# A change to a kernel

A Trainium2 kernel in raw Bass. Each change is traced through the code before it is run; then its result is given, and at the end why.

## The inputs

From the reference program:

~~~python
kernel_name = 'mk_gnn_ffn_d1_gnn_r8_32ab7c'
~~~

The reference program's inputs, by name, type and shape:

~~~text
x: float32 [12500, 256]
src: int32 [212500]
dst: int32 [212500]
L0_gnn_W_layer: float32 [256, 256]
L0_gnn_b_layer: float32 [256]
L0_gnn_w_a1: float32 [1, 256]
L0_gnn_b_a1: float32 [1]
L0_gnn_w_a2: float32 [1, 256]
L0_gnn_b_a2: float32 [1]
L0_ffn_W_gat: float32 [256, 16]
L0_ffn_att_src: float32 [4, 4]
L0_ffn_att_dst: float32 [4, 4]
L0_ffn_b_gat: float32 [16]
L0_ffn_ln_gamma: float32 [16]
L0_ffn_ln_beta: float32 [16]
L0_ffn_W1: float32 [4, 256, 512]
L0_ffn_b1: float32 [4, 512]
L0_ffn_W2: float32 [4, 512, 256]
L0_ffn_b2: float32 [4, 256]
L0_ffn_edge_index: int32 [2, 131072]
~~~

## The kernel

This version passes the check below. Parts that the changes do not touch are left out, as marked.

~~~python
from contextlib import ExitStack, contextmanager
import numpy as np
import concourse.bass as bass
from concourse import mybir
FP32 = mybir.dt.float32
I32 = mybir.dt.int32
BF16 = mybir.dt.bfloat16
ALU = mybir.AluOpType
ACT = mybir.ActivationFunctionType
AX = mybir.AxisListType
P = 128
NODES = 12500
D = 256
TILES = -(-NODES // P)
PADDED = TILES * P
LAST = NODES - (TILES - 1) * P
W = 2048
HEADER_PARTS = 125
HEADERS = NODES // HEADER_PARTS
EXPERTS, HEADS, HID = 4, 4, 512
HE = HEADS * EXPERTS
EPS = 1e-5
BIG = 1e30
TAG = 0x20000000
TAG_FLOAT = float(np.array([TAG], np.int32).view(np.float32)[0])
LOW = (1 << 14) - 1
PAD_ROW = PADDED - 1
GW_IN = 24
ROW = D + 1
U = 16
class Graph:
    def __init__(self, edges):
        self.edges = edges
        self.tiles = -(-(edges + NODES) // P)
        self.cols = 16 * -(-self.tiles // 16)
        self.steps = U * -(-(self.tiles + TILES - 1) // U)
        self.jj = -(-(self.cols + TILES) // P)
        self.q = self.jj * P
GNN = Graph(212500)
GATE_EDGES = 131072
GATE_TILES = -(-(GATE_EDGES + NODES) // P)
GC = 66
GATE_CHUNKS = GATE_TILES // GC
assert GATE_CHUNKS * GC == GATE_TILES
BATCH = 6
BATCHES = GC // BATCH
CH = 20
ITEMS = 18
FIRST_AT = 23
GATE_RING = 4
GROUPS = TILES // 2
SLOTS = GROUPS * EXPERTS
SUMS_AT = FIRST_AT + GATE_CHUNKS * ITEMS
HALF = W // 2
MIX_RING = 9
C = 29
CHUNKS = GNN.steps // C
assert CHUNKS * C == GNN.steps and CHUNKS % 2 == 0
PAIRS_FIRST, PAIRS_BETWEEN = 14, 4
BANKS = 3
HOTS, AHEAD = 4, 2
SORT_AT = (3, 8, 13, 18, 23)
POINTS = len(SORT_AT)
class Tally:
    def __init__(self, sem, start=0):
        self.sem, self.base, self.local = sem, start, 0
        self.made = 0
    def add(self, ins, k=1):
        ins.then_inc(self.sem, k)
        return self.pass_by(k)
    def pass_by(self, k=1):
        self.local += k
        self.made += k
        return self.n
    @property
    def n(self):
        return self.base + self.local
@contextmanager
def loop(eng, count, *tallies):
    starts, made = [t.n for t, _ in tallies], [t.made for t, _ in tallies]
    with eng.Fori(0, count) as i:
        for (t, per), s in zip(tallies, starts):
            t.base, t.local = s + i * per, 0
        yield i
    for (t, per), s, m in zip(tallies, starts, made):
        assert t.made - m == per, (t.made - m, per)
        t.base, t.local, t.made = s + count * per, 0, m + count * per
def halves(v, j):
    x = v.rearrange("p (x b l) -> p x b l", b=2, l=1 << j)
    return x[:, :, 0, :], x[:, :, 1, :]
# ... lines 91 to 103 left out
def sort_asks():
    at, n = [], 59
    for m in range(7):
        at += [n, n + 2 + m]
        n += 14 + m
    return at + [n + 1, n + 15, n + 36]
def gate_turn_buffers():
    c, order = (45 + 11) % 2, []
# ... lines 112 to 124 left out
MIX_LOADS_AT = (SUMS_AT + 12) // 2
SQRT_AT = (SUMS_AT + 7) // 2
TOP_AT = (SUMS_AT + 12) // 2
MIX_FROM = (SUMS_AT + 14) // 2 + 1
def mixed_by(n):
    return max(0, min((n - MIX_FROM + 1) * 3 // 2, GROUPS - 12))
def gate_item(position):
    c, k = divmod(position - FIRST_AT, ITEMS)
    return (c, k) if 0 <= c < GATE_CHUNKS else (None, position - SUMS_AT)
def program(nc, a, out, consts):
    ctx = ExitStack()
    with ctx:
        def sb(name, shape, dt=FP32):
            return ctx.enter_context(nc.sbuf_tensor(name, shape, dt))
        def sem(name):
            return ctx.enter_context(nc.semaphore(name))
        def dram(name, shape, dt=FP32):
            return nc.dram_tensor(name, shape, dt, kind="Internal").ap()
# ... lines 143 to 148 left out
        MEM = sb("MEM", [P, 30720 + 17552])
        R1, WK = MEM[:, 0:30720], MEM[:, 30720:]
        FK = sb("FK", [P, 1280])
        FI = sb("FI", [P, 1280])
        S, E, A = WK[:, 0:4112], WK[:, 4112:11792], WK[:, 11792:17552]
        sort_bufs = [WK[:, 1920 + i * W:1920 + (i + 1) * W] for i in range(2)]
        spare = WK[:, 6016:7040]
        XR = R1[:, 0:TILES * D].rearrange("p (t d) -> p t d", d=D)
        ACC = R1[:, 0:TILES * ROW].rearrange("p (t d) -> p t d", d=ROW)
        FREE = TILES * ROW
        rings = [v.rearrange("p (s w) -> p s w", w=ROW) for v in
                 (WK[:, 7040:7040 + C * ROW], MEM[:, FREE:FREE + C * ROW])]
        KS = MEM[:, FREE + 3914:FREE + 3914 + GNN.q]
        GI = WK[:, 14496:14496 + GNN.q]
        RV = WK[:, 16416:16416 + GNN.q // 2].bitcast(BF16)
# ... lines 164 to 175 left out
        hot = sb("hot", [P, HOTS, P])
        block_row = sb("block_row", [1, 2, C], I32)
        chain = sb("chain", [2, 2, C + 1])
        resets = sb("resets", [2, C])
        brought = sb("brought", [C, 4])
        ps = ctx.enter_context(nc.psum_tensor("ps", [P, 8 * 512], FP32))
        nb = R1[:, FREE:]
        xn = [nb[:, s * 256:(s + 1) * 256] for s in range(2)]
        xT = [nb[:, 512 + s * 256:768 + s * 256] for s in range(2)]
        lin = [nb[:, 1024 + s * 258:1024 + (s + 1) * 258] for s in range(2)]
        w_nat = nb[:, 1540:2052].rearrange("p (k d) -> p k d", k=2)
        wa = nb[:, 2052:2056].rearrange("p (k w) -> p k w", k=2)
        bcol = nb[:, 2056:2062].rearrange("p (k r) -> p k r", k=2)
        ba = nb[0:3, 2062:2064]
        proj = nb[:, 2400:2916].rearrange("p (k n) -> p k n", k=2)
        bias_row = nb[0:3, 2916:3174]
        bias_cut = [nb[0:3, 3180 + i * 129:3180 + (i + 1) * 129].bitcast(BF16) for i in range(4)]
        bias_parts = bias_cut[3]
        bn = WK[:, 7040:7040 + 6 * TILES].rearrange("p (t s) -> p t s", s=6)
        psT = [ps[:, 2048 + s * 512:2048 + s * 512 + 256] for s in range(2)]
        psL = [ps[:, 3072 + s * 512:3072 + s * 512 + 258] for s in range(2)]
        consts_in, w_in = sem("consts_in"), sem("w_in")
        x_in = [sem(f"x_in{c}") for c in range(7)]
        filled, keys_in = sem("filled"), sem("keys_in")
        dve_done, to_turn, turned = sem("dve_done"), sem("to_turn"), sem("turned")
        stat_ready, std_ready = sem("stat_ready"), sem("std_ready")
        bias_spread = sem("bias_spread")
        prep_turned, prep_copied, proj_ready = sem("prep_turned"), sem("prep_copied"), sem("proj_ready")
        xn_ready, xn_turned, xT_ready = sem("xn_ready"), sem("xn_turned"), sem("xT_ready")
        lin_ready, lin_copied = sem("lin_ready"), sem("lin_copied")
        rows_out = [sem(f"rows_out{s}") for s in range(2)]
        idx_ready, gate_idx_ready = sem("idx_ready"), sem("gate_idx_ready")
        headers_made = sem("headers_made")
        rows_landed = [sem(f"rows_landed{s}") for s in range(2)]
        maxima_ready, blocks_out = sem("maxima_ready"), sem("blocks_out")
        marks_made, block_row_in = sem("marks_made"), [sem(f"block_row_in{s}") for s in range(2)]
        marks_turned, marks_taken = sem("marks_turned"), sem("marks_taken")
        firsts_ready, scores_turned = sem("firsts_ready"), sem("scores_turned")
        resets_turned, resets_kept = sem("resets_turned"), sem("resets_kept")
        lasts_ready, lasts_turned, chain_ready = sem("lasts_ready"), sem("lasts_turned"), sem("chain_ready")
        chain_turned, falls_ready, weights_turned = sem("chain_turned"), sem("falls_ready"), sem("weights_turned")
        apart, edge_rows, ones_set = sem("apart"), sem("edge_rows"), sem("ones_set")
        falls_turned = sem("falls_turned")
        weights_kept, falls_kept = sem("weights_kept"), sem("falls_kept")
        hot_ready, summed, added = sem("hot_ready"), sem("summed"), sem("added")
        residual_in = [sem(f"residual_in{s}") for s in range(2)]
        residual_last = sem("residual_last")
        residual_used, x1_out = sem("residual_used"), sem("x1_out")
        gate_w_in, gate_w_ready = sem("gate_w_in"), sem("gate_w_ready")
        norm_ready, norm_turned, xT7_ready = sem("norm_ready"), sem("norm_turned"), sem("xT7_ready")
        table_summed, table_ready = sem("table_summed"), sem("table_ready")
        xT7_out, table_out = ([sem(f"{n}{s}") for s in range(2)] for n in ("xT7_out", "table_out"))
        weights_in = sem("weights_in")
        xe_in = [sem(f"xe_in{s}") for s in range(2)]
        hid_ready, gelu_done = sem("hid_ready"), sem("gelu_done")
        y_ready, y_copied = sem("y_ready"), sem("y_copied")
        y_out = [sem(f"y_out{s}") for s in range(4)]
        exp_ready, exp_done = sem("exp_ready"), sem("exp_done")
        gate_landed = [sem(f"gate_landed{s}") for s in range(GATE_RING)]
        flags_turned, flags_taken = sem("flags_turned"), sem("flags_taken")
        edge_scores_turned, sources_kept = sem("edge_scores_turned"), sem("sources_kept")
        ends_ready, ends_turned, chains_ready = sem("ends_ready"), sem("ends_turned"), sem("chains_ready")
        chains_turned, shares_ready, shares_done = sem("chains_turned"), sem("shares_ready"), sem("shares_done")
        shares_turned, shares_kept = sem("shares_turned"), sem("shares_kept")
        join_ready, join_turned, join_taken = sem("join_ready"), sem("join_turned"), sem("join_taken")
        parts_ready, plain_ready, agg_ready, agg_added = (sem(n) for n in (
            "parts_ready", "plain_ready", "agg_ready", "agg_added"))
        sums_ready, sums_taken = sem("sums_ready"), sem("sums_taken")
        var_ready, std_made, top_ready, top_done = (sem(n) for n in ("var_ready", "std_made", "top_ready", "top_done"))
        gates_need = sem("gates_need")
        fin_in = [sem(f"fin_in{s}") for s in range(MIX_RING)]
        fin_ready = sem("fin_ready")
        fin_out = [sem(f"fin_out{s}") for s in range(MIX_RING)]
        block = ctx.enter_context(nc.Block())
        NP2 = TILES // 2
        FT = FI[0:C, :]
        EB, FSB, T1, AD, MF = (FT[:, 130 * i:130 * (i + 1)] for i in range(5))
        VM = FT[:, 650:908].rearrange("p (v n) -> p v n", v=2)
        EX = FT[:, 910:1039]
        weights = FI[:, 1040:1040 + 4 * C].rearrange("p (v k s) -> p v k s", v=2, k=2)
        falls = FI[:, 1040 + 4 * C:1040 + 6 * C].rearrange("p (v s) -> p v s", v=2)
        neg_rows = FI[:, 1040 + 6 * C:1040 + 8 * C].rearrange("p (v s) -> p v s", v=2)
        at_math = 7 * 512
        ps_scores, ps_marks = ps[0:C, at_math:at_math + P], ps[0:C, at_math + P:at_math + P + 64].bitcast(BF16)
        ps_lasts, ps_resets = ps[0:2, at_math + 192:at_math + 192 + C], ps[0:2, at_math + 224:at_math + 224 + C]
        ps_chain, ps_weights = ps[0:C, at_math + 256:at_math + 258], ps[:, at_math + 264:at_math + 264 + 2 * C]
        xin = [E[:, 4096 + s * 1792:4096 + (s + 1) * 1792].rearrange("p (t d) -> p t d", d=D)
               for s in range(2)]
        SEVEN = 7
        SEVENS = TILES // SEVEN
        norm7 = [S[:, s * 2048:s * 2048 + SEVEN * D] for s in range(2)]
        xT7 = [A[:, s * 2048:s * 2048 + SEVEN * D] for s in range(2)]
# ... lines 268 to 276 left out
        def take(size):
            taken_to[0] += size
            return slice(taken_to[0] - size, taken_to[0])
        taken_to = [0]
        GR = R1[:, take(GATE_RING * GC * GW_IN)].rearrange("p (r t w) -> p r t w", r=GATE_RING, w=GW_IN)
        GACC = R1[0:3 * CH, take(PADDED + P)]
# ... lines 283 to 313 left out
        def tiles_of(first, n):
            return R1[:, first:first + TILES * n].rearrange("p (t n) -> p t n", n=n)
# ... lines 316 to 329 left out
            def load_keys(rows, cols, parts):
                n = rows.shape[0] // parts
                r, c = (sort_bufs[i].bitcast(I32) for i in range(2))
                sp.dma_start(r[0:parts, 0:n], rows.rearrange("(p c) -> p c", p=parts)).then_inc(keys_in, 16)
                sp.dma_start(c[0:parts, 0:n], cols.rearrange("(p c) -> p c", p=parts)).then_inc(keys_in, 16)
                sp.dma_start(r[0:HEADER_PARTS, n:n + HEADERS], consts["headers"]).then_inc(keys_in, 16)
# ... lines 336 to 350 left out
            def rows(table, width, base, pair):
                for s in range(2):
                    sp.wait_ge(lin_copied, base + pair * 2 + s + 1)
                    sp.dma_start(table[bass.ds((pair * 2 + s) * P, P), :], lin[s][:, 0:width]).then_inc(rows_out[s], 16)
                    if table is h_table:
                        sp.dma_start(table[bass.ds((pair * 2 + s) * P + PADDED, P), :],
                                     lin[s][:, 1:1 + width]).then_inc(rows_out[s], 16)
# ... lines 358 to 414 left out
            def load_xe(g):
                sp.dma_start(xe[:, g % 2].rearrange("p t k n -> p t (k n)"),
                             xT_tiles[2 * g:2 * g + 2, :, :].rearrange("t p n -> p t n")).then_inc(xe_in[g % 2], 16)
            y_view = y_rows.rearrange("(g t p) (e d) -> g e p t d", t=2, p=P, d=D)
            x1_view = x1_rows.rearrange("(g t p) d -> g p t d", t=2, p=P)
            def store_y(n):
                sp.wait_ge(y_copied, n + 1)
                sp.dma_start(y_view[n // 4, n % 4], ystage[:, n % 4]).then_inc(y_out[n % 4], 16)
            def load_mix(g):
                s = g % MIX_RING
                if g >= MIX_RING:
                    sp.wait_ge(fin_out[s], 16 * (g // MIX_RING))
                for e in range(EXPERTS):
                    sp.wait_ge(y_out[e], 16 * (g + 1))
                sp.dma_start(yin[s], y_rows[2 * g * P:2 * (g + 1) * P, :].rearrange("(t p) w -> p t w", p=P)).then_inc(fin_in[s], 16)
                sp.dma_start(x1in[s], x1_view[g]).then_inc(fin_in[s], 16)
# ... lines 431 to 445 left out
                if n == MIX_LOADS_AT:
                    sp.wait_ge(sums_taken, 4)
                    while mixes < MIX_RING:
                        load_mix(mixes)
                        mixes += 1
                while n >= MIX_LOADS_AT and mixes < mixed_by(n) + MIX_RING and mixes < g - 1:
                    load_mix(mixes)
                    mixes += 1
            for g in range(mixes, GROUPS):
                load_mix(g)
        @block.gpsimd
        def _(pool):
            r, c = (sort_bufs[i].bitcast(I32) for i in range(2))
            pool.memset(r, PAD_ROW).then_inc(filled, 1)
            pool.memset(c, 0).then_inc(filled, 1)
            pool.memset(XR[:, TILES - 1, :], 0.0).then_inc(filled, 2)
            pool.wait_ge(w_in, 16 * 7)
            pool.tensor_copy(bcol[:, :, 1:3], bcol[:, :, 0:1].broadcast_to([P, 2, 2])).then_inc(bias_spread, 1)
            for s in range(2):
                pool.wait_ge(rows_out[s], 32 * NP2)
            pool.wait_ge(idx_ready, 1)
            for c in range(CHUNKS):
                if c == 2:
                    pool.wait_ge(filled, 8)
                    pool.iota(sort_bufs[gate_turn_buffers()[13][0]].bitcast(I32)[:, HALF:W], pattern=[[-1, HALF]],
                              base=2 * P * HALF - 1 - P * HALF, channel_multiplier=-HALF).then_inc(headers_made, 1)
                if c == 1:
                    pool.wait_ge(maxima_ready, 1)
                    pool.wait_ge(marks_made, 1)
                for j in range(C):
                    q = c * C + j
                    if c >= 2:
                        pool.wait_ge(summed, q - 2 * C + 1)
                    pool.indirect_dma_start(rings[c % 2][:, j, :], None, h_table,
                                            bass.IndirectOffsetOnAxis(ap=GI.bitcast(I32)[:, q:q + 1], axis=0)
                                            ).then_inc(rows_landed[c % 2], 16)
            for s in range(2):
                pool.wait_ge(table_out[s], 16 * (SEVENS // 2))
            pool.wait_ge(x1_out, 16 * 7)
            pool.wait_ge(norm_ready, TILES)
            pool.wait_ge(gate_idx_ready, 1)
            for c in range(GATE_CHUNKS):
                if c >= GATE_RING:
                    pool.wait_ge(parts_ready, c - GATE_RING + 1)
                for j in range(GC):
                    q = c * GC + j
                    pool.indirect_dma_start(GR[:, c % GATE_RING, j, :], None, gate_table,
                                            bass.IndirectOffsetOnAxis(ap=FI.bitcast(I32)[:, q:q + 1], axis=0)
                                            ).then_inc(gate_landed[c % GATE_RING], 16)
            for g in range(GROUPS):
                s = g % MIX_RING
                pool.wait_ge(fin_ready, 2 * (g + 1))
                if g < GROUPS - 1:
                    pool.dma_start(out[2 * g * P:2 * (g + 1) * P, :].rearrange("(t p) d -> p t d", p=P),
                                   x1in[s]).then_inc(fin_out[s], 16)
                else:
                    pool.dma_start(out[(TILES - 2) * P:(TILES - 1) * P, :], x1in[s][:, 0, :]).then_inc(fin_out[s], 16)
                    pool.dma_start(out[(TILES - 1) * P:, :], x1in[s][0:LAST, 1, :]).then_inc(fin_out[s], 16)
            for s in range(MIX_RING):
                pool.wait_ge(fin_out[s], 16 * (GROUPS // MIX_RING + (s < GROUPS % MIX_RING) + (s == (GROUPS - 1) % MIX_RING)))
        @block.scalar
        def _(act):
            for k in range(4):
                act.wait_ge(prep_turned, 4)
                act.copy(proj[:, k % 2, (k // 2) * P:(k // 2 + 1) * P], ps[:, 2048 + k * P:2048 + (k + 1) * P]).then_inc(prep_copied, 1)
            act.wait_ge(prep_turned, 5)
            for kd in range(2):
                act.copy(proj[:, kd, D:D + 2], ps[:, 2560 + 2 * kd:2562 + 2 * kd]).then_inc(prep_copied, 1)
            act.copy(bias_row[:, D:D + 2], ps[0:3, 3072:3074]).then_inc(prep_copied, 1)
            act.wait_ge(stat_ready, 1)
            act.activation(rstd[:, :], stat[:, :, 1], ACT.Sqrt, bias=eps[:, :]).then_inc(std_ready, 1)
            act.wait_ge(std_ready, 2)
            def normalise(dest, src, t):
                return act.activation(dest, src[:, bass.ds(t, 1), 0:D].rearrange("p o d -> p (o d)"), ACT.Identity,
                                      bias=shift[:, bass.ds(t, 1)], scale=rstd[:, bass.ds(t, 1)])
            def norm_x(t, s, first=False):
                if not first:
                    act.wait_ge(xn_turned, t - 1)
                normalise(xn[s], XR, t).then_inc(xn_ready, 1)
            def keep_xT(t, s, first=False):
                act.wait_ge(xn_turned, t + 1)
                if not first:
                    act.wait_ge(lin_ready, t - 1)
                act.copy(xT[s], psT[s]).then_inc(xT_ready, 1)
            def keep_lin(t, s, i=None):
                act.wait_ge(lin_ready, t + 1)
                if i is not None:
                    act.wait_ge(rows_out[s], i * 32)
                act.copy(lin[s], psL[s]).then_inc(lin_copied, 1)
# ... lines 535 to 545 left out
            def rows_of(c):
                act.activation(neg_rows[:, c % 2, :], RV[:, c * C:(c + 1) * C], ACT.Identity, scale=-1.0,
                               bias=1.0).then_inc(edge_rows, 1)
            def distance(q):
                c, j = divmod(q, C)
                if j == 0:
                    act.wait_ge(edge_rows, c + 1)
                if q >= HOTS:
                    act.wait_ge(summed, q - HOTS + 1)
                act.activation(hot[:, q % HOTS, :], iota_row[:, :], ACT.Abs,
                               bias=neg_rows[:, c % 2, j:j + 1]).then_inc(apart, 1)
# ... lines 557 to 586 left out
            def normalise_seven(g, s, first):
                if not first:
                    act.wait_ge(norm_turned, 4 * g - 4)
                for z in range(SEVEN):
                    normalise(norm7[s][:, z * D:(z + 1) * D], ACC, g * SEVEN + z).then_inc(norm_ready, 1)
            def keep_table(g, s, i):
                act.wait_ge(table_summed, g + 1)
                if i is not None:
                    act.wait_ge(table_out[s], i * 16)
                act.copy(table7[s], ps7[s]).then_inc(table_ready, 1)
# ... lines 597 to 610 left out
            def gelu(n):
                if n >= 2:
                    act.wait_ge(y_ready, n - 1)
                for f in range(4):
                    act.wait_ge(hid_ready, n * 4 + (f | 1) + 1)
                    act.activation(hidT[:, n % 2, f, :], ps[:, (n % 2) * 1024 + f * 256:(n % 2) * 1024 + (f + 1) * 256],
                                   ACT.Gelu, bias=b1_cols[:, 4 * (n % 4) + f:4 * (n % 4) + f + 1]).then_inc(gelu_done, 1)
            def gate_step(c, k):
                if k == 1:
                    act.wait_ge(edge_scores_turned, c + 1)
                    act.copy(gVM[:, 0, :, 1:P + 1], ps_src).then_inc(sources_kept, 1)
                if k == 3:
                    act.wait_ge(shares_ready, c + 1)
                    act.activation(gEX, gVM[:, 0], ACT.Exp).then_inc(shares_done, 1)
                if k == 4:
                    act.wait_ge(shares_turned, c + 1)
                    act.copy(GR[:, c % GATE_RING, :, HE:CH], ps_shares.rearrange("p h t -> p t h")).then_inc(shares_kept, 1)
            for n in range(SLOTS):
                gelu(n)
# ... lines 630 to 640 left out
        def _(dve):
            done, ask = Tally(dve_done), Tally(to_turn)
            def link(ins, tally=None):
                tally = tally or done
                dve.wait_ge(tally.sem, tally.add(ins))
            back = Tally(turned)
            def answer(n=1):
                dve.wait_ge(turned, back.pass_by(n))
# ... lines 649 to 657 left out
            def statistics():
                mean, var_ = stat[:, :, 0], stat[:, :, 1]
                link(dve.tensor_tensor(var_, bn[:, :, 1], bn[:, :, 4], ALU.subtract))
                link(dve.tensor_tensor(mean, bn[:, :, 1], bn[:, :, 4], ALU.add))
                link(dve.tensor_scalar(mean, mean, 0.5, None, ALU.mult))
                link(dve.tensor_tensor(var_, var_, var_, ALU.mult))
                link(dve.tensor_tensor(bn[:, :, 2], bn[:, :, 2], bn[:, :, 5], ALU.add))
                link(dve.tensor_scalar(bn[:, :, 2], bn[:, :, 2], 1.0 / D, None, ALU.mult))
                link(dve.scalar_tensor_tensor(var_, var_, 0.25, bn[:, :, 2], ALU.mult, ALU.add))
            def scales(std_count):
                dve.wait_ge(std_ready, std_count)
                link(dve.reciprocal(rstd[:, :], rstd[:, :]))
                dve.scalar_tensor_tensor(shift[:, :], stat[:, :, 0], -1.0, rstd[:, :], ALU.mult, ALU.mult).then_inc(std_ready, 1)
# ... lines 671 to 705 left out
                def stage(j, tally=None):
                    (lo, hi), (olo, ohi) = halves(sort_bufs[cur[0]], j), halves(sort_bufs[1 - cur[0]], j)
                    done.add(dve.tensor_tensor(olo, lo, hi, ALU.min))
                    yield
                    link(dve.tensor_tensor(ohi, lo, hi, ALU.max), tally)
                    cur[0] = 1 - cur[0]
                    yield
                def directed_stage(j, k):
                    split = dict(d=2, m=1 << (k - 1 - j), b=2, l=1 << j)
                    va, vb = (sort_bufs[x].rearrange("p (h d m b l) -> p h d m b l", **split)
                              for x in (cur[0], 1 - cur[0]))
                    for d in range(2):
                        lo, hi = va[:, :, d, :, 0, :], va[:, :, d, :, 1, :]
                        done.add(dve.tensor_tensor(vb[:, :, d, :, d, :], lo, hi, ALU.min))
                        done.add(dve.tensor_tensor(vb[:, :, d, :, 1 - d, :], lo, hi, ALU.max))
                        if d:
                            dve.wait_ge(dve_done, done.n)
                            cur[0] = 1 - cur[0]
                        yield
                def flip(k, tally=None):
                    link(dve.tensor_scalar(sort_bufs[1 - cur[0]], sort_bufs[cur[0]], signs[:, k - 11:k - 10],
                                           None, ALU.mult), tally)
                    cur[0] = 1 - cur[0]
# ... lines 729 to 766 left out
            def spread_units(g, keys):
# ... lines 768 to 772 left out
                bufs = [WK[:, 1920 + i * g.q:1920 + (i + 1) * g.q].bitcast(I32) for i in range(4)]
                cu, at = keys.bitcast(I32), -1
                for bit in range(6, -1, -1):
                    by = 1 << bit
                    mask, moving = bufs[0], bufs[1]
                    at = 2 if at != 2 else 3
                    new = bufs[at]
                    link(dve.tensor_scalar(mask, cu, 31 - 21 - bit, 31, ALU.logical_shift_left, ALU.arith_shift_right))
                    link(dve.tensor_tensor(moving, cu, mask, ALU.bitwise_and))
# ... lines 782 to 796 left out
            def gather_index(keys, n, own, dest, scratch, last):
                k_int = keys.bitcast(I32)
                e0, e1, e2 = (scratch[:, i * n:(i + 1) * n].bitcast(I32) for i in range(3))
                link(dve.tensor_scalar(e0, k_int, LOW, None, ALU.bitwise_and))
                link(dve.tensor_scalar(e1, k_int, 14, LOW, ALU.logical_shift_right, ALU.bitwise_and))
                link(dve.tensor_scalar(e2, e0, 0, None, ALU.is_equal))
                link(dve.tensor_scalar(e1, e1, 1 + own, None, ALU.add))
                link(dve.tensor_tensor(e1, e1, e2, ALU.mult))
                link(dve.tensor_tensor(e0, e0, e1, ALU.add))
                last(dve.tensor_scalar(dest.bitcast(I32), e0, -1, 0, ALU.add, ALU.max))
# ... lines 807 to 840 left out
                def both(width):
                    return sort_bufs[cur[0]][:, 0:width], sort_bufs[1 - cur[0]][:, 0:width]
                def stage(j, width, tally=None):
                    (lo, hi), (olo, ohi) = (halves(v, j) for v in both(width))
                    done.add(dve.tensor_tensor(olo, lo, hi, ALU.min))
                    if width == W:
                        yield
                    link(dve.tensor_tensor(ohi, lo, hi, ALU.max), tally)
                    cur[0] = 1 - cur[0]
                    yield
                def directed_stage(j, k):
                    split = dict(d=2, m=1 << (k - 1 - j), b=2, l=1 << j)
                    va, vb = (v.rearrange("p (h d m b l) -> p h d m b l", **split) for v in both(HALF))
                    for d in range(2):
                        lo, hi = va[:, :, d, :, 0, :], va[:, :, d, :, 1, :]
                        done.add(dve.tensor_tensor(vb[:, :, d, :, d, :], lo, hi, ALU.min))
                        done.add(dve.tensor_tensor(vb[:, :, d, :, 1 - d, :], lo, hi, ALU.max))
                    dve.wait_ge(dve_done, done.n)
                    cur[0] = 1 - cur[0]
                    yield
                def flip(i, tally=None):
                    old, new = both(HALF)
                    link(dve.tensor_scalar(new, old, signs[:, i:i + 1], None, ALU.mult), tally)
                    cur[0] = 1 - cur[0]
                    yield
# ... lines 866 to 935 left out
            def marks(c):
                dve.wait_ge(marks_turned, c + 1)
                done.add(dve.tensor_scalar(brought[:, 2:3], ps_marks[:, 0:1], -1.0, None, ALU.add))
                link(dve.tensor_scalar(EB[:, 1:P + 1], ps_marks, 0.5, BIG, ALU.subtract, ALU.mult), taken)
                dve.tensor_tensor_scan(FSB[:, 1:P + 1], EB[:, 1:P + 1], EB[:, 1:P + 1], BIG, ALU.min,
                                       ALU.min).then_inc(firsts_ready, 1)
# ... lines 942 to 975 left out
            def add_chunk(c):
# ... lines 977 to 979 left out
                for first, n in ((0, 15), (15, C - 15)):
# ... lines 981 to 984 left out
                    for j in range(first, first + n):
# ... lines 986 to 989 left out
                        target = R1[:, bass.ds(blocks[j - first] * ROW, ROW)]
                        at = 2048 + q % BANKS * 512
                        if q:
                            dve.wait_ge(added, q)
                        dve.scalar_tensor_tensor(target, target, falls[:, p, j:j + 1], ps[:, at:at + ROW],
                                                 ALU.mult, ALU.add).then_inc(added, 1)
            taken, lasts = Tally(marks_taken), Tally(lasts_ready)
# ... lines 997 to 1016 left out
            def residual(i, s):
                dve.wait_ge(residual_in[s], (i + 1) * 16)
                tiles = [14 * i + 7 * s + z for z in range(7)]
                x1 = [ACC[:, bass.ds(t, 1), 0:D].rearrange("p o d -> p (o d)") for t in tiles]
                for z, t in enumerate(tiles):
                    done.add(dve.scalar_tensor_tensor(x1[z], x1[z], rden[:, bass.ds(t, 1)], xin[s][:, z, :], ALU.mult, ALU.add))
                dve.wait_ge(dve_done, done.n)
                used.add(dve.memset(brought[0:1, 3:4], 0.0))
                for z, t in enumerate(tiles):
                    done.add(dve.bn_stats(bn[:, bass.ds(t, 1), :].rearrange("p o s -> p (o s)"), x1[z]))
# ... lines 1027 to 1036 left out
            def keep_turned(g, s, i):
                if i is not None:
                    dve.wait_ge(table_summed, g - 1)
                    dve.wait_ge(xT7_out[s], i * 16)
                for b in range(4):
                    dve.wait_ge(norm_turned, 4 * g + b + 1)
                    part = slice(512 * b, min(512 * b + 512, SEVEN * D))
                    dve.tensor_copy(xT7[s][:, part], ps[:, part]).then_inc(xT7_ready, 1)
# ... lines 1045 to 1069 left out
            def y_copy(n):
                if n >= 4:
                    dve.wait_ge(y_out[n % 4], 16 * (n // 4))
                dve.wait_ge(y_ready, n + 1)
                dve.tensor_tensor(ystage[:, n % 4],
                                  ps[:, 2048 + n % 2 * 512:2560 + n % 2 * 512].rearrange("p (t d) -> p t d", t=2),
                                  b2_all[:, n % 4:n % 4 + 1, :].broadcast_to([P, 2, D]), ALU.add).then_inc(y_copied, 1)
            def plain_hots(c, b):
                at = c * GC + b * BATCH
                rows = rel[:, at:at + BATCH].rearrange("p (s o) -> p s o", o=1)
                dve.tensor_tensor(plain[:, b % 2], iota_row[:, :].rearrange("p (o n) -> p o n", o=1)
                                  .broadcast_to([P, BATCH, P]), rows.broadcast_to([P, BATCH, P]),
                                  ALU.is_equal).then_inc(plain_ready, 1)
            def columns(c, first, n):
                _, at = nc.values_load_multi_w_load_instructions(
                    first_rows[0:1, c * GC + first:c * GC + first + n], engines=[mybir.EngineType.DVE], min_val=0,
                    max_val=PADDED - 1, skip_runtime_bounds_check_because="the rows of sorted keys, of which none is above PADDED - 1")
                return at
            def gate_step(c, k):
                p = c % 2
                chunk = GR[:, c % GATE_RING]
                edges = slice(1, P + 1)
                def line(v):
                    return v.rearrange("p h n -> p (h n)")
# ... lines 1094 to 1104 left out
                if k == 1:
                    AL, MF = gAM[:, 0], gAM[:, 1]
# ... lines 1107 to 1154 left out
                if k == 5:
                    link(dve.tensor_copy(parts[:, :, 1, :], chunk[:, :, 0:CH]))
                    dve.tensor_tensor(parts[:, :, 2, :], chunk[:, :, 0:CH], parts[:, :, 1, :], ALU.subtract).then_inc(parts_ready, 1)
                    dve.wait_ge(join_turned, c + 1)
                    (at,) = columns(c, 0, 1)
                    link(dve.tensor_copy(join_col, ps_join), joined)
                    target = GACC[:, bass.ds(at, 1)]
                    if c:
                        dve.wait_ge(agg_added, c * GC)
                    link(dve.tensor_scalar(target, target, join_col, None, ALU.mult))
                    plain_hots(c, 0)
                if 6 <= k < 6 + BATCHES:
# ... lines 1167 to 1169 left out
                    first = c * GC + b * BATCH
                    at = columns(c, b * BATCH, BATCH)
                    for j in range(BATCH):
                        dve.wait_ge(agg_ready, 2 * (c * BATCHES + b) + j // 3 + 1)
                        if first + j:
                            dve.wait_ge(agg_added, first + j)
                        target = GACC[:, bass.ds(at[j], P)]
                        bank = (psA, psB)[j // 3] + j % 3 * P
                        dve.tensor_tensor(target, target, ps[0:3 * CH, bank:bank + P], ALU.add).then_inc(agg_added, 1)
            flags_read, ends, chains, joins, joined = (Tally(v) for v in (flags_taken, ends_ready, chains_ready, join_ready, join_taken))
            flags_read.pass_by()
            def per_score(v):
                return v.rearrange("p (o n) -> p o n", o=1).broadcast_to([P, TILES, HE])
# ... lines 1183 to 1237 left out
            def mix(g):
                s = g % MIX_RING
                dve.wait_ge(fin_in[s], 32 * (g // MIX_RING + 1))
                before = {}
                for e in range(EXPERTS):
                    for z in range(2):
                        if e:
                            dve.wait_ge(dve_done, before[z])
                        o = dve.scalar_tensor_tensor(x1in[s][:, z, :], yin[s][:, z, e * D:(e + 1) * D],
                                                     gates[:, 2 * g + z, e:e + 1],
                                                     x1in[s][:, z, :], ALU.mult, ALU.add)
                        if e < EXPERTS - 1:
                            before[z] = done.add(o)
                        else:
                            fins.add(o)
# ... lines 1253 to 1269 left out
        def _(pe):
            asked = Tally(to_turn)
            def asked_for():
                pe.wait_ge(to_turn, asked.pass_by())
# ... lines 1274 to 1289 left out
            def turn_x(t, s, first=False):
                pe.wait_ge(xn_ready, t + 1)
                if not first:
                    pe.wait_ge(xT_ready, t - 1)
                for k in range(2):
                    ins = pe.transpose(psT[s][:, k * P:(k + 1) * P], xn[s][:, k * P:(k + 1) * P], ident[:, :])
                ins.then_inc(xn_turned, 1)
            def project_x(t, s, first=False):
                pe.wait_ge(xT_ready, t + 1)
                if not first:
                    pe.wait_ge(lin_copied, t - 1)
                for k in range(2):
                    pe.matmul(psL[s], xT[s][:, k * P:(k + 1) * P], proj[:, k, :], start=k == 0, stop=False)
                pe.matmul(psL[s], ones_bf[:, :], bias_parts, start=False, stop=True).then_inc(lin_ready, 1)
            def project_pairs(first, last):
                for i in range(first, last):
                    for s in range(2):
                        turn_x(2 * i + 1 + s, 1 - s)
                        project_x(2 * i + s, s)
# ... lines 1309 to 1314 left out
            def sort_turn(c, n=16):
                asked_for()
                for i in range(n):
                    ins = pe.transpose(ps[:, i * P:(i + 1) * P], sort_bufs[c][:, i * P:(i + 1) * P], ident[:, :])
                    if i in (n // 2 - 1, n - 1):
                        ins.then_inc(turned, 1)
            for n, c in enumerate(turn_buffers()):
                sort_turn(c)
                if n % 2 and n // 2 < 7:
                    project_pairs(PAIRS_FIRST + n // 2 * PAIRS_BETWEEN, PAIRS_FIRST + (n // 2 + 1) * PAIRS_BETWEEN)
            project_pairs(PAIRS_FIRST + 7 * PAIRS_BETWEEN, NP2 - 1)
            turn_x(TILES - 1, 1)
            project_x(TILES - 2, 0)
            project_x(TILES - 1, 1)
            asked_for()
            for j in range(GNN.q // P):
                ins = pe.transpose(ps[:, j * P:(j + 1) * P], KS[:, j * P:(j + 1) * P], ident[:, :])
            ins.then_inc(turned, 1)
            gate_turns = dict(zip(sort_asks(), gate_turn_buffers()))
            def turn_at(c, point):
                unit = c * POINTS + point
                if unit in gate_turns:
                    sort_turn(*gate_turns[unit])
            def turn_marks(c):
                if c:
                    pe.wait_ge(marks_taken, c)
                pe.transpose(ps_marks, RV[:, c * C:(c + 1) * C], ident_bf[:, :]).then_inc(marks_turned, 1)
            pe.wait_ge(lin_copied, TILES)
            pe.wait_ge(marks_made, 1)
            turn_marks(0)
            for c in range(CHUNKS):
                p = c % 2
                pe.wait_ge(firsts_ready, c + 1)
                pe.transpose(ps_resets, FSB[:, P:P + 1].broadcast_to([C, 2]), ident[0:C, 0:C]).then_inc(resets_turned, 1)
                pe.wait_ge(resets_kept, c + 1)
                pe.wait_ge(rows_landed[p], 16 * C * (c // 2 + 1))
                pe.transpose(ps_scores, rings[p][:, :, D], ident[:, :]).then_inc(scores_turned, 1)
                pe.wait_ge(lasts_ready, c + 1)
                pe.transpose(ps_lasts, FT[:, 390:650].rearrange("p (v n) -> p n v", v=2)[:, P, :],
                             ident[0:C, 0:C]).then_inc(lasts_turned, 1)
                pe.wait_ge(chain_ready, c + 1)
                pe.transpose(ps_chain, chain[:, p, 0:C], ident[0:2, 0:2]).then_inc(chain_turned, 1)
                pe.wait_ge(exp_done, c + 1)
                pe.transpose(ps_weights[:, 0:C], EX[:, 1:P + 1], ident[0:C, 0:C]).then_inc(weights_turned, 1)
                pe.wait_ge(weights_kept, 2 * c + 2)
                pe.wait_ge(falls_ready, c + 1)
                pe.transpose(ps_weights[:, C:2 * C], MF[:, 1:P + 1], ident[0:C, 0:C]).then_inc(falls_turned, 1)
                for j in range(C):
                    q = c * C + j
                    pe.wait_ge(hot_ready, q + 1)
                    if q >= BANKS:
                        pe.wait_ge(added, q - BANKS + 1)
                    at = 2048 + q % BANKS * 512
                    pe.matmul(ps[:, at:at + ROW], hot[:, q % HOTS, :], rings[p][:, j, :],
                              start=True, stop=True).then_inc(summed, 1)
                    if j == 4 and c < CHUNKS - 1:
                        pe.wait_ge(falls_kept, c + 1)
                        turn_marks(c + 1)
                    if j - 2 in SORT_AT:
                        turn_at(c, SORT_AT.index(j - 2))
            pe.wait_ge(gate_w_ready, 1)
            pe.wait_ge(added, GNN.steps)
            def turn_seven(g, s, first):
                for z in range(SEVEN):
                    if not first and z % 2 == 0:
                        pe.wait_ge(xT7_ready, 4 * g - 4 + z // 2 + 1)
                    pe.wait_ge(norm_ready, g * SEVEN + z + 1)
                    for k in range(2):
                        part = slice(z * D + k * P, z * D + (k + 1) * P)
                        ins = pe.transpose(ps[:, part], norm7[s][:, part], ident[:, :])
                    if z % 2 or z == SEVEN - 1:
                        ins.then_inc(norm_turned, 1)
            def project_seven(g, s, first):
                pe.wait_ge(xT7_ready, 4 * g + 4)
                if not first:
                    pe.wait_ge(table_ready, g - 1)
                for z in range(SEVEN):
                    for k in range(2):
                        ins = pe.matmul(ps7[s][:, z * GW_IN:(z + 1) * GW_IN],
                                        xT7[s][:, z * D + k * P:z * D + (k + 1) * P], gate_w[:, k, :],
                                        start=k == 0, stop=k == 1)
                ins.then_inc(table_summed, 1)
# ... lines 1397 to 1410 left out
            def hidden(n):
                g, e = divmod(n, EXPERTS)
                if e == 0:
                    pe.wait_ge(xe_in[g % 2], 16 * (g // 2 + 1))
                for f in range(4):
                    if n >= 2:
                        pe.wait_ge(gelu_done, (n - 2) * 4 + (f | 1) + 1)
                    for k in range(2):
                        ins = pe.matmul(ps[:, (n % 2) * 1024 + f * 256:(n % 2) * 1024 + (f + 1) * 256],
                                        w1[:, k, e * HID + f * P:e * HID + (f + 1) * P],
                                        xe[:, g % 2, :, k, :], start=k == 0, stop=k == 1)
                    ins.then_inc(hid_ready, 1)
            def outputs(n):
                pe.wait_ge(gelu_done, (n + 1) * 4)
                if n >= 2:
                    pe.wait_ge(y_copied, n - 1)
                at = 2048 + n % 2 * 512
                for t in range(2):
                    for f in range(4):
                        ins = pe.matmul(ps[:, at + t * 256:at + (t + 1) * 256],
                                        hidT[:, n % 2, f, t * P:(t + 1) * P], w2[:, 4 * (n % 4) + f, :],
                                        start=f == 0, stop=f == 3)
                ins.then_inc(y_ready, 1)
            def gate_step(c, k):
                chunk = GR[:, c % GATE_RING]
                if k == 0:
                    pe.wait_ge(flags_taken, c + 1)
                    if c:
                        pe.wait_ge(agg_added, c * GC)
                    pe.matmul(ps_first, ones_row[:, :], rel[0:1, c * GC:(c + 1) * GC], start=True, stop=True)
                    pe.transpose(ps_flags, flags[:, c * GC:(c + 1) * GC], ident_bf[:, :]).then_inc(flags_turned, 1)
                if k == 1:
                    pe.wait_ge(flags_taken, c + 2)
                    pe.wait_ge(gate_landed[c % GATE_RING], 16 * GC * (c // GATE_RING + 1))
                    for h in range(HEADS):
                        pe.transpose(ps_src[:, h, :], chunk[:, :, HE + h], ident[:, :])
                    for h in range(HEADS):
                        ins = pe.transpose(ps_dst[:, h, :], chunk[:, :, HE + 4 + h], ident[:, :])
                    ins.then_inc(edge_scores_turned, 1)
                if k == 2:
                    pe.wait_ge(ends_ready, c + 1)
                    pe.transpose(ps_res, gFSB[:, P:P + 1].broadcast_to([GC, 8]), ident[0:GC, 0:GC])
                    pe.transpose(ps_ends, gAM[:, :, :, P], ident[0:GC, 0:GC])
                    pe.transpose(ps_heads, gVM[:, 1, :, 0], ident[0:GC, 0:GC]).then_inc(ends_turned, 1)
                if k == 3:
                    pe.wait_ge(chains_ready, c + 1)
                    pe.transpose(ps_carry[:, 0:8], chain_f[:, c % 2, 0:GC], ident[0:8, 0:8])
                    pe.transpose(ps_carry[:, 8:12], chain_b[:, 1:GC + 1], ident[0:4, 0:4]).then_inc(chains_turned, 1)
                if k == 4:
                    pe.wait_ge(shares_done, c + 1)
                    for h in range(HEADS):
                        ins = pe.transpose(ps_shares[:, h, :], gEX[:, h, 1:P + 1], ident[0:GC, 0:GC])
                    ins.then_inc(shares_turned, 1)
                if k == 5:
                    pe.wait_ge(join_ready, c + 1)
                    pe.matmul(ps_join, join_row, ident[0:1, 0:1], start=True, stop=True).then_inc(join_turned, 1)
                if 6 <= k < 6 + BATCHES:
                    b = k - 6
                    pe.wait_ge(plain_ready, c * BATCHES + b + 1)
                    pe.wait_ge(parts_ready, c + 1)
                    pe.wait_ge(join_taken, c + 1)
                    for j in range(BATCH):
                        if j % 3 == 0 and b:
                            pe.wait_ge(agg_added, c * GC + (b - 1) * BATCH + j + 3)
                        at = (psA, psB)[j // 3] + j % 3 * P
                        ins = pe.matmul(ps[0:3 * CH, at:at + P], parts[:, b * BATCH + j].rearrange("p k c -> p (k c)"),
                                        plain[:, b % 2, j, :], start=True, stop=True)
                        if j % 3 == 2:
                            ins.then_inc(agg_ready, 1)
            def fold_sums(i):
                if i == 0:
                    pe.wait_ge(agg_added, GATE_TILES)
                if i >= 2:
                    pe.wait_ge(sums_taken, i - 1)
                for t in range(25 * i, min(25 * i + 25, TILES)):
                    at = (psA, psB)[i % 2] + (t - 25 * i) * CH
                    ins = pe.matmul(ps[:, at:at + CH], GACC[:, t * P:(t + 1) * P], fold, start=True, stop=True)
                ins.then_inc(sums_ready, 1)
            hidden(0)
# ... lines 1490 to 1500 left out
def shape_constants():
    part = np.arange(P)
    def sign(k):
        return np.where((part >> (k - 11)) & 1, -1.0, 1.0)
    signs = np.stack([sign(11)] + [sign(k) * sign(k - 1) for k in range(12, 19)], axis=1)
    return {
        "ident": np.eye(P, dtype=np.float32),
        "iota_row": np.tile(part.astype(np.float32), (P, 1)),
        "signs": signs.astype(np.float32),
        "part_id": part.astype(np.float32)[:, None],
        "headers": np.arange(NODES, dtype=np.int32).reshape(HEADER_PARTS, HEADERS),
    }
def kernel(**inputs):
# ... lines 1514 to 1517 left out
    for full, array in inputs.items():
# ... lines 1519 to 1521 left out
        a[name] = nc.dram_tensor(f"in_{name}", array.shape, mybir.dt.from_np(array.dtype), kind="ExternalInput").ap()
    for name, array in shape_constants().items():
        arrays[f"const_{name}"] = array
        consts[name] = nc.dram_tensor(f"const_{name}", array.shape, mybir.dt.from_np(array.dtype),
                                      kind="ExternalInput").ap()
    out = nc.dram_tensor("out", (NODES, D), FP32, kind="ExternalOutput").ap()
# ... lines 1528 to 1530 left out
~~~

## The check

Each version is built for the chip and then run in the instruction-level simulator with its race detector on. The run must end, and the outputs must be finite and agree with the reference within bounds. A version can fail by a data race, a semaphore race, a deadlock, NaN or inf, wrong values, a read of memory that it has not written, or a refusal by the build. The simulator fills memory that was never written with NaN and refuses most reads of bytes that still belong to an earlier tile. The race detector takes semaphore waits and drains, with what follows from them, as order. Queue order serves between TensorE's matmuls and transposes, except in the row-tile case below; on another engine it does not order a compute instruction's write after an earlier compute instruction's read, whatever the distance. It also counts as data races, when nothing orders them, two engines on one PSUM bank and 32-partition quadrant, reads included; two matmuls from different row tiles of one tiling mode into one bank and quadrant; and two Pool instructions in which different Q7 cores both read or both write the same 16 partitions, the cores being counted from each operand's start partition. A wait on an engine's compute instruction covers its earlier compute instructions. Most reads of SBUF or PSUM bytes last written under another tensor's name are refused, padding included.

## Change 1, to the kernel above

~~~diff
--- before.py
+++ after.py
@@ -52,6 +52,7 @@
 SLOTS = GROUPS * EXPERTS
 SUMS_AT = FIRST_AT + GATE_CHUNKS * ITEMS
 HALF = W // 2
+LIMIT = 6
 MIX_RING = 9
 C = 29
 CHUNKS = GNN.steps // C
@@ -476,6 +477,9 @@
                     q = c * C + j
                     if c >= 2:
                         pool.wait_ge(summed, q - 2 * C + 1)
+                    if q >= LIMIT:
+                        before, at = divmod(q - LIMIT, C)
+                        pool.wait_ge(rows_landed[before % 2], 16 * (C * (before // 2) + at + 1))
                     pool.indirect_dma_start(rings[c % 2][:, j, :], None, h_table,
                                             bass.IndirectOffsetOnAxis(ap=GI.bitcast(I32)[:, q:q + 1], axis=0)
                                             ).then_inc(rows_landed[c % 2], 16)
@@ -489,6 +493,9 @@
                     pool.wait_ge(parts_ready, c - GATE_RING + 1)
                 for j in range(GC):
                     q = c * GC + j
+                    if q >= LIMIT:
+                        before, at = divmod(q - LIMIT, GC)
+                        pool.wait_ge(gate_landed[before % GATE_RING], 16 * (GC * (before // GATE_RING) + at + 1))
                     pool.indirect_dma_start(GR[:, c % GATE_RING, j, :], None, gate_table,
                                             bass.IndirectOffsetOnAxis(ap=FI.bitcast(I32)[:, q:q + 1], axis=0)
                                             ).then_inc(gate_landed[c % GATE_RING], 16)
~~~

### Trace

1. Hunks in order.
 - Hunk 1 adds the constant `LIMIT = 6`, next to `HALF` and `MIX_RING`. No buffer or shape changes.
 - Hunk 2 adds, in the Pool loop over `CHUNKS`, a wait on `rows_landed[before % 2]` before each gather from `q = 6` on.
 - Hunk 3 adds, in the Pool loop over `GATE_CHUNKS`, a wait on `gate_landed[before % GATE_RING]` before each gather from `q = 6` on.

2. Hunk 1: is the name already in use? The printed constants hold `LAST`, `LOW` and `BIG`, but no `LIMIT`. In the Pool function, `before` and `at` are plain Python integers with no other printed reader there. Hunk 1 is harmless.

3. Sizes. `TILES` = 98. GNN tiles = ceil(225000/128) = 1758, and 1758 + 97 = 1855 rounds up to 1856 steps. So `CHUNKS` = 64 with `C` = 29. `GATE_TILES` = ceil(143572/128) = 1122, so `GATE_CHUNKS` = 17 with `GC` = 66.

4. Can a threshold in hunk 2 never be reached?
 - q = 6: divmod(0, 29) = (0, 0), wait `rows_landed[0] >= 16`. Six gathers (q = 0..5) are issued, up to 96.
 - q = 29: divmod(23, 29) = (0, 23), wait for 384 on semaphore 0. All of chunk 0 is issued, 464.
 - q = 64: divmod(58, 29) = (2, 0), wait `rows_landed[0] >= 16*(29+1)` = 480. Gathers 58..63 can bring it to 560.
 - q = 1855: divmod(1849, 29) = (63, 22), wait `rows_landed[1] >= 16*(29*31+23)` = 14752, of a final 14848.
 Every target is covered by gathers issued earlier on Pool. The gathers themselves wait for nothing later, so no cycle arises.

5. Which increments meet the wait at q = 6? Every gather of chunk 0 carries `.then_inc(rows_landed[c % 2], 16)`, and q = 0..5 were issued with no wait among them. The value 16 is meant to say that gather 0 has landed. Gather 3 finishing first would also give 16, and on hardware single +1 posts from several gathers could add up to 16. The Trainium skill's DMA page says that two DMAs in flight sharing one semaphore let such a wait pass before the earlier one has landed, and asks for one semaphore per in-flight slot. Issue from one Pool queue is no completion order.

6. Does some other wait narrow this to gather 0 alone? In chunk 0 the branches `c == 1`, `c == 2` and `c >= 2` are all skipped, and the only earlier waits are on `rows_out`, `idx_ready` and the like. Nothing waits on `rows_landed` before q = 6. PE's wait is `16 * C * (c // 2 + 1)` = 464, which needs all 29 gathers and orders none of them singly. The wait at 16 can therefore be met by different increments.

7. Was the old use of this semaphore free of that? For q = 58, `pool.wait_ge(summed, 1)` follows PE's matmul for q = 0, which stands behind PE's wait for 464. So no increment past 464 comes before that wait is met, and all increments below it are needed. Full totals were unambiguous; the new partial totals are not.

8. Middle trip: at q = 64 the wait for 480 has base 464 fully landed, yet gathers 58..63 all post to semaphore 0. Any one supplies the missing 16. The same ambiguity repeats each chunk.

9. Hunk 3. q = 6 waits `gate_landed[0] >= 16` with six gathers in flight, the same shape. q = 66: divmod(60, 66) = (0, 60), wait 976 of 1056. q = 1121: divmod(1115, 66) = (16, 59), wait `gate_landed[0] >= 16*(264+60)` = 5184, of a final 5280. These are reachable too, so no hang, and ambiguous in the same way. The lines of `gate_step` left out do not touch this.

10. Does an early pass corrupt data? The destinations `rings[c % 2][:, j, :]` are distinct within a chunk, and reuse still stands behind `summed` and `parts_ready`. Consumers still wait for full totals. Values would stay right; the waits serve only as a throttle. No new data access exists, so a data race or wrong values do not follow.

11. Weighing. The one fault is the partial wait on a semaphore shared by six gathers in flight, met first at q = 6 of the GNN loop on every schedule, and again in the gate loop. The check counts a wait that different increments can meet as a semaphore race, harmless data or not. The residual doubt is whether the detector takes gathers from one Pool queue as completing in order. The forecast is a semaphore race.

Verdict before the run: it fails with a semaphore race (chance of passing: 14 in 100).

### Result

The version failed with a semaphore race.

~~~text
SemaphoreRace: Pool (I-1175) waits for semaphore $130 rows_landed0 >= 16, which can be met by Pool (I-1157) (incremented it to 16) and also by Pool (I-1172) (incremented it to 96): on hardware the wait may pass after either.
~~~

## Trying a fix

Step 5 found it: for `rows_landed0 >= 16` at q = 6, I-1157 reaching 16 and I-1172 reaching 96 are likely gathers 0 and 5. A wait must count every gather issued on its semaphore; draining each six does so without new semaphores. The `gate_landed` wait needs the same.

~~~diff
--- before.py
+++ after.py
@@ -478,6 +478,6 @@
                     if c >= 2:
                         pool.wait_ge(summed, q - 2 * C + 1)
-                    if q >= LIMIT:
-                        before, at = divmod(q - LIMIT, C)
+                    if q and j % LIMIT == 0:
+                        before, at = divmod(q - 1, C)
                         pool.wait_ge(rows_landed[before % 2], 16 * (C * (before // 2) + at + 1))
                     pool.indirect_dma_start(rings[c % 2][:, j, :], None, h_table,
@@ -494,6 +494,6 @@
                 for j in range(GC):
                     q = c * GC + j
-                    if q >= LIMIT:
-                        before, at = divmod(q - LIMIT, GC)
+                    if q and j % LIMIT == 0:
+                        before, at = divmod(q - 1, GC)
                         pool.wait_ge(gate_landed[before % GATE_RING], 16 * (GC * (before // GATE_RING) + at + 1))
                     pool.indirect_dma_start(GR[:, c % GATE_RING, j, :], None, gate_table,
~~~

At q = 6 the wait becomes 96, all six gathers; at q = 29 it is 464, all of chunk 0; at q = 64 it is 560. The gate loop waits 96 at q = 6 and 1056 at q = 66. Each later increment follows its wait, and at most six gathers stay in flight in each loop. Targets are reachable, and consumer totals and ring reuse are unchanged. A small risk remains in left-out code. Chance of passing: 94 in 100.

The patched version passed the check.

The pass confirms that draining clears the reported race, and the build and values hold; the patched version was not run on a chip. The `gate_landed` edit was not tested alone. The patch adds more order than needed: gather 6 now waits for gathers 0 to 5, giving up the sliding overlap but keeping six at most. "A wait must count every gather issued" is too strict: ones ordered after the wait, or after the counted ones, may stay uncounted. No other printed place needs mending.

## Why change 1 failed

A wait for a partial count of equal DMA increments, like the gathers' here, is safe only if each increment it leaves out is ordered after the wait or after the counted increments. The message applies that rule, and the Trainium skill's DMA page gives its ground. Before the change, full chunk totals and `summed` protected the GNN gathers; `parts_ready` did the same for the gate ring.

On a chip the wait may indeed pass early, but by the code only the throttle loosens: ring reuse waits on `summed`, and PE waits for full totals. Wrong data is unlikely (not run).

The trace in hindsight. The forecast was right, and steps 5 and 6 decided it. The recount agrees: 1856 steps, 64 chunks, 384 at q = 29, 480 at q = 64, 14752 of 14848 at q = 1855, and in the gate loop 976 at q = 66 and 5184 of 5280 at q = 1121. The doubt in step 11, whether gathers from one Pool queue count as completing in order, is settled: they do not. Step 9 named the same fault in the gate loop; the message does not reach it, and the patched version removes it there with full totals on `gate_landed`. Step 9 also spoke of left-out `gate_step` lines, but the printed Pool loop carries that finding alone.

To carry over. When a throttle wait is added to a stream of DMAs, check whether its target is a partial count on a semaphore that several DMAs in flight increment. A full total of all DMAs issued on that semaphore so far is unambiguous, at the price of draining them. A partial count is safe too where every increment it leaves out is ordered after the wait or after the counted increments. Otherwise DMAs that a wait must tell apart while they are in flight need different semaphores, and every consumer's wait must be recounted over them.
